# A change to a kernel

A Trainium2 kernel in raw Bass. Each change is traced through the code before it is run; then its result is given, and at the end why.

## The inputs

From the reference program:

~~~python
kernel_name = 'mk_recurrent_d1_jaxref_r8_d548a4'
~~~

The reference program's inputs, by name, type and shape:

~~~text
L0_attn_X: float32 [4, 1024, 128]
L0_attn_Wq: float32 [128, 1024]
L0_attn_Wk: float32 [128, 1024]
L0_attn_Wv: float32 [128, 1024]
L0_attn_Wpost: float32 [1024, 128]
L0_ffn_weight: float32 [128, 128]
L0_ffn_bias: float32 [128]
~~~

## The kernel

This version passes the check below. Parts that the changes do not touch are left out, as marked.

~~~python
from contextlib import ExitStack
import concourse.bass as bass
from concourse import mybir
def gated_attention_kernel(nc, x, wq, wk, wv, wpost, ffn_w, ffn_b, ident_in, neg_eye_in, out):
    F32, F32R = mybir.dt.float32, mybir.dt.float32r
    ALU, ACT, AX = mybir.AluOpType, mybir.ActivationFunctionType, mybir.AxisListType
    P = 128
    B, S, D = x.shape
    HD = wq.shape[1]
    DH = 64
    HP = HD // (2 * DH)
    NP = B * HP
    NT = B * S // P
    KT = S // P
    HALF = 512
    NS = 2 * NP
    QT = HALF // P
    NB = S // P
    QBK = 4
    LN_EPS, Q_EPS, Q_MAX, QB = 1e-5, 1e-30, 7.5, 32
    xn_d = nc.dram_tensor("xn_scratch", (NT, P, D), F32, kind="Internal").ap()
    gate_d = nc.dram_tensor("gate_scratch", (NT, P, D), F32, kind="Internal").ap()
    att_d = nc.dram_tensor("att_scratch", (NP, P, S), F32, kind="Internal").ap()
    x_t = x.rearrange("b (t p) d -> p (b t) d", p=P)
    out_t = out.rearrange("b (t p) d -> p (b t) d", p=P)
    xn_t = xn_d.rearrange("t p d -> p t d")
    gate_t = gate_d.rearrange("t p d -> p t d")
    def extras(s, r):
        n, half = s // 2, s % 2
        before, behind = [], []
        if half == 0:
            if n + 1 < NP and r < 2:
                before.append(("qk"[r], n + 1, 0))
                behind.append(("qk"[r], n + 1, 1))
            if r == 2 and n > 0:
                behind.append(("turn_x", n - 1))
            if r == 3 and n > 0:
                before.append(("ffn", n - 1))
        else:
            if n + 1 < NP and r == 0:
                before.append(("v", n + 1, 0))
                behind.append(("v", n + 1, 1))
            if r == 1 and n == 0:
                before.append(("w",))
            if r == 1 and n % HP in (4, 5) and n // HP + 1 < B:
                behind.append(("x", n // HP + 1, n % HP - 4))
        if r == 2 - half and s > 0:
            before.append(("den", s - 1))
        if r == 2 and half == 1:
            before.append(("quant", n))
        if r == 3 and s + 1 < NS:
            behind.append(("turn", s + 1))
        return before, behind
    FILLS = [("v", 0, 0), ("v", 0, 1), ("turn", 0)]
# ... lines 55 to 61 left out
    own = [slice(0, DH), slice(DH, P)]
    halves = (slice(0, HALF), slice(HALF, S))
    with ExitStack() as ctx:
        sb = lambda n, s, d=F32: ctx.enter_context(nc.sbuf_tensor(n, s, d))
        sem = lambda n: ctx.enter_context(nc.semaphore(n))
        w_q, w_k, w_v = (sb(f"w_{n}", [P, HD]) for n in "qkv")
        xT = [sb(f"xTs{b}", [P, S]) for b in range(B)]
        q_hi, q_lo, k_hi, k_lo = ([sb(f"{n}{z}", [P, S], F32R) for z in (0, 1)] for n in ("q_hi", "q_lo", "k_hi", "k_lo"))
        max_rows = [sb(f"max_rows{z}", [P, HALF], F32R) for z in (0, 1)]
        ones_r = sb("ones_r", [P, P], F32R)
        vals = [sb(f"vals{z}", [P, KT, P]) for z in (0, 1)]
        probs = [sb(f"probs{k}", [P, 2, HALF]) for k in range(KT)]
        prob_sum = [sb(f"prob_sum{z}", [P, 2, HALF]) for z in (0, 1)]
        raw = [sb(f"raw{z}", [P, HALF]) for z in (0, 1)]
        inv = [sb(f"inv_sum{z}", [P, HALF]) for z in (0, 1)]
        att = [sb(f"att{z}", [P, HALF]) for z in (0, 1)]
        half_maxes = sb("half_maxes", [P, 2, QT, 2])
        maxes = sb("maxes", [P, 2, DH])
        ident = sb("ident2", [P, P])
        ones = sb("ones", [P, DH])
        neg_eye = sb("neg_eye", [P, QT])
        x_in = sb("x_in", [P, NB, D])
        squares = sb("squares", [P, NB, D])
        xn = [sb(f"xn{b}", [P, NB, D]) for b in range(B)]
# ... lines 86 to 93 left out
        ffn_wT = sb("ffn_wT", [P, D])
        quant_T = sb("quant_T", [P, D])
        bias = sb("bias", [P, D])
        gate = [sb(f"gate{z}", [P, D]) for z in (0, 1)]
        scores = [ctx.enter_context(nc.psum_tensor(f"scores{u}", [P, 2, HALF], F32)) for u in (0, 1)]
        acc = ctx.enter_context(nc.psum_tensor("acc", [P, HALF], F32))
        peaks = ctx.enter_context(nc.psum_tensor("peaks", [P, 2, HALF], F32))
        extra = ctx.enter_context(nc.psum_tensor("extra", [P, HALF], F32))
# ... lines 102 to 104 left out
        x0_loaded = [sem(f"x0_loaded{k}") for k in (0, 1)]
        summed, means_ready, squared, centred = sem("summed"), sem("means_ready"), sem("squared"), sem("centred")
        var_summed, var_ready, root_ready = sem("var_summed"), sem("var_ready"), sem("root_ready")
        inverse_ready, refined, xn_ready, ln_saved = sem("inverse_ready"), sem("refined"), sem("xn_ready"), sem("ln_saved")
        block_maxima, block_scales, block_inverses = sem("block_maxima"), sem("block_scales"), sem("block_inverses")
        xT_ready = sem("xT_ready")
        blocks_step, unscaled, quant_step, w_quantised = sem("blocks_step"), sem("unscaled"), sem("quant_step"), sem("w_quantised")
        gate_stored = [sem(f"gate_stored{z}") for z in (0, 1)]
        consts_set = sem("consts_set")
        first_filled = sem("first_filled")
        extra_filled, extra_read = sem("extra_filled"), sem("extra_read")
# ... lines 116 to 118 left out
        scores_ready, probs_ready, probs_summed = sem("scores_ready"), sem("probs_ready"), sem("probs_summed")
        pv_done, acc_read = sem("pv_done"), sem("acc_read")
        inverted, normalised = sem("inverted"), sem("normalised")
        stored = [sem(f"stored{z}") for z in (0, 1)]
        block = ctx.enter_context(nc.Block())
        N_SET = 5
        first = {("x", 0, 0): scores[0][:, 0, :], ("q", 0, 0): acc[:, :], ("k", 0, 0): extra[:, :],
                 ("x", 0, 1): scores[0][:, 1, :], ("q", 0, 1): scores[1][:, 0, :], ("k", 0, 1): scores[1][:, 1, :]}
        FIRST = list(first)
        FIRST_PEAKS = (0, 2, 4, 6, 1, 3, 5, 7)
        parts = [(0, 0, NB // 2), (0, NB // 2, NB // 2)] + [(b, 0, NB) for b in range(1, B)]
        def part_of(b, k):
            return k if b == 0 else b + 1
        def high_number(use):
            name, n, half = use
            return 4 * n + 1 + ("qk".index(name) + 2 * half if n == 0 else 2 * "qk".index(name) + half)
        def above(eng, s, value):
            if value > 0:
                eng.wait_ge(s, value)
        def is_filled(eng, use):
            if use in first:
                eng.wait_ge(first_filled, FIRST.index(use) + 1)
            else:
                eng.wait_ge(extra_filled, fill_number[use] + 1)
        def bank(use):
            return first.get(use, extra[:, :])
        def is_read(eng, use):
            eng.wait_ge(extra_read, number[use] + 1)
        @block.sync
        def _(sp):
            def load_x(b):
                sp.dma_start(x_in[:, :, :], x[b].rearrange("(t p) d -> p t d", p=P)).then_inc(x_loaded, 16)
            def save_xn(b):
                sp.wait_ge(xn_ready, 2 * b + 2)
                sp.dma_start(xn_d[b * NB:(b + 1) * NB, :, :].rearrange("t p d -> p t d"), xn[b][:, :, :]).then_inc(ln_saved, 16)
            for k in (0, 1):
                ts = slice(k * NB // 2, (k + 1) * NB // 2)
                sp.dma_start(x_in[:, ts, :], x[0].rearrange("(t p) d -> p t d", p=P)[:, ts, :]).then_inc(x0_loaded[k], 16)
            for w, src in ((w_q, wq), (w_k, wk), (w_v, wv)):
                sp.dma_start(w[:, 0:P], src[:, 0:P]).then_inc(w0_loaded, 16)
            sp.dma_start(ffn_in[:, :], ffn_w).then_inc(ffn_w_loaded, 16)
            sp.dma_start(ident[:, :], ident_in).then_inc(ident_loaded, 16)
            for w, src in ((w_q, wq), (w_k, wk), (w_v, wv)):
                sp.dma_start(w[:, P:HD], src[:, P:HD]).then_inc(w_loaded, 16)
            sp.dma_start(neg_eye[:, :], neg_eye_in).then_inc(consts_loaded, 16)
            sp.dma_start(bias[:, :], ffn_b.rearrange("(a d) -> a d", a=1).broadcast_to([P, D])).then_inc(consts_loaded, 16)
            save_xn(0)
            load_x(1)
            def store_gate(t):
                is_read(sp, ("ffn", t))
                sp.dma_start(gate_d[t, :, :], gate[t % 2][:, :]).then_inc(gate_stored[t % 2], 16)
            def store_att(s):
                sp.wait_ge(normalised, s + 1)
                sp.dma_start(att_d[s // 2, :, halves[s % 2]], att[s % 2][:, :]).then_inc(stored[s % 2], 16)
            for s in range(NS):
                n, half = s // 2, s % 2
                if half == 1 and n % HP == 4 and n // HP + 1 < B:
                    save_xn(n // HP + 1)
                    if n // HP + 2 < B:
                        load_x(n // HP + 2)
                if s > 1:
                    store_att(s - 2)
                if half == 0 and n > 0:
                    store_gate(n - 1)
            store_att(NS - 2)
            store_att(NS - 1)
            store_gate(NP - 1)
            for z in (0, 1):
                sp.wait_ge(stored[z], 16 * NP)
                sp.wait_ge(gate_stored[z], 16 * NP // 2)
            sp.wait_ge(ln_saved, 16 * B)
        @block.tensor
        def _(pe):
            mm = nc.tensor.matmul
            col = [(0, 0), (0, DH)]
            row = [(0, 0), (DH, 0)]
            def fill(use):
                if use in first:
                    return first[use], first_filled
                above(pe, extra_read, number[use])
                return extra[:, :], extra_filled
            def has_xT(b, half):
                if b == 0:
                    pe.wait_ge(xT_ready, half + 1)
                else:
                    is_read(pe, ("x", b, 1))
            def project(use):
                name, n, half = use
                z, at = n % 2, (n % HP) * P
                w, filled = fill(use)
                pe.wait_ge(w_loaded if n > 0 else w0_loaded, 48)
                has_xT(n // HP, half)
                weights = w_q if name == "q" else w_k
                for h in (0, 1):
                    last = mm(w[own[h], :], weights[:, at + h * DH:at + (h + 1) * DH], xT[n // HP][:, halves[half]],
                              start=True, stop=True, tile_position=col[h])
                last.then_inc(filled, 1)
            def project_v(use):
                _, n, half = use
                at = (n % HP) * P
                w, filled = fill(use)
                pe.wait_ge(w_loaded if n > 0 else w0_loaded, 48)
                has_xT(n // HP, 1)
                for t in range(QT):
# ... lines 223 to 241 left out
            def turn(use):
                w, filled = fill(use)
                pe.wait_ge(maxima_ready, use[1] + 1)
                for h in (0, 1):
                    last = mm(w[own[h], 0:P], maxes[:, h, :], ident[:, :], start=True, stop=True, tile_position=col[h])
                last.then_inc(filled, 1)
# ... lines 248 to 254 left out
            def ffn(use):
                w, filled = fill(use)
                is_read(pe, ("turn_x", use[1]))
                mm(w[:, 0:D], quant_T[:, :], ffn_wT[:, :], start=True, stop=True).then_inc(filled, 1)
            def run(use):
                kind = use[0]
                if kind in ("q", "k"):
                    project(use)
                elif kind == "v":
                    project_v(use)
                elif kind == "x":
                    transpose_x(use)
                elif kind == "den":
                    sums(use)
                elif kind == "turn":
                    turn(use)
                elif kind == "turn_x":
                    turn_square(use, quant[use[1] % 2][:, :])
                elif kind == "quant":
                    pass
                elif kind == "w":
                    turn_square(use, ffn_wq[:, :])
                else:
                    ffn(use)
# ... lines 279 to 306 left out
            def weigh(s, j):
                if j == 0:
                    above(pe, acc_read, s)
                    is_read(pe, ("v", s // 2, 1))
                pe.wait_ge(probs_ready, 8 * s + j + 1)
                for h in (0, 1):
                    last = mm(acc[own[h], :], vals[(s // 2) % 2][:, j, own[h]], probs[j][:, h, :],
                              start=(j == 0), stop=(j == KT - 1), tile_position=col[h])
                last.then_inc(pv_done, 1)
# ... lines 316 to 359 left out
                        run(use)
            weigh(NS - 1, 6)
            weigh(NS - 1, 7)
            for use in (("den", NS - 1), ("turn_x", NP - 1), ("ffn", NP - 1)):
                run(use)
        @block.scalar
        def _(act):
            sa = nc.scalar
            def negate_means(p):
                b, t0, nt = parts[p]
                act.wait_ge(summed, p + 1)
                sa.activation(stats[:, 5, b, t0:t0 + nt], stats[:, 0, b, t0:t0 + nt], ACT.Copy, scale=-1.0 / D).then_inc(means_ready, 1)
            def centre(p):
                b, t0, nt = parts[p]
                act.wait_ge(means_ready, p + 1)
                for t in range(t0, t0 + nt):
                    last = sa.activation(x_in[:, t, :], x_in[:, t, :], ACT.Identity, bias=stats[:, 5, b, t:t + 1])
                last.then_inc(centred, 1)
            def square(p):
                b, t0, nt = parts[p]
                act.wait_ge(centred, p + 1)
                sa.activation(squares[:, t0:t0 + nt, :], x_in[:, t0:t0 + nt, :], ACT.Square).then_inc(squared, 1)
            def root(p):
                b, t0, nt = parts[p]
                act.wait_ge(var_summed, p + 1)
                var = stats[:, 1, b, t0:t0 + nt]
                sa.activation(var, var, ACT.Identity, scale=1.0 / D, bias=eps[:, :]).then_inc(var_ready, 1)
                act.wait_ge(var_ready, p + 1)
                sa.activation(stats[:, 2, b, t0:t0 + nt], var, ACT.Sqrt).then_inc(root_ready, 1)
            def scale_rows(b, part):
                act.wait_ge(refined, 4 * part_of(b, 0) + 4)
                for t in range(4 * part, 4 * part + 4):
                    last = sa.activation(xn[b][:, t, :], x_in[:, t, :], ACT.Copy, scale=stats[:, 3, b, t:t + 1])
                last.then_inc(xn_ready, 1)
            def unscale(t):
                act.wait_ge(block_inverses, t // NB + 1)
                act.wait_ge(extra_read, number["quant", t])
                for c in range(QBK):
                    last = sa.activation(extra[:, 2 * P + c * QB:2 * P + (c + 1) * QB], xn[t // NB][:, t % NB, c * QB:(c + 1) * QB],
                                         ACT.Copy, scale=blk_inv[:, t, c:c + 1])
                last.then_inc(unscaled, 1)
            def copy_xT(use):
                _, b, half = use
                is_filled(act, use)
                sa.copy(xT[b][:, halves[half]], bank(use)).then_inc(xT_ready, 1)
            def copy_xT_later(use):
                _, b, half = use
                is_filled(act, use)
                sa.copy(xT[b][:, halves[half]], bank(use)).then_inc(extra_read, 1)
            def high(use):
                name, n, half = use
                is_filled(act, use)
                dst = (q_hi if name == "q" else k_hi)[n % 2]
                sa.copy(dst[:, halves[half]], bank(use)).then_inc(highs_ready, 1)
            def copy_v(use):
                _, n, half = use
                is_filled(act, use)
                sa.copy(vals[n % 2][:, half * QT:(half + 1) * QT, :].rearrange("p t e -> p (t e)"), bank(use)).then_inc(extra_read, 1)
            def copy_sums(s):
                above(act, normalised, s - 1)
                is_filled(act, ("den", s))
                sa.copy(inv[s % 2][:, :], extra[:, :]).then_inc(extra_read, 1)
            def copy_square(use, dst):
                is_filled(act, use)
                sa.copy(dst[:, :], extra[:, 0:P]).then_inc(extra_read, 1)
            def copy_acc(s):
                act.wait_ge(pv_done, 8 * s + 8)
                above(act, normalised, s - 1)
                sa.copy(raw[s % 2][:, :], acc[:, :]).then_inc(acc_read, 1)
            def exps(s, j):
                act.wait_ge(scores_ready, 8 * s + j + 1)
                if s > 0:
                    act.wait_ge(pv_done, 8 * (s - 1) + j + 1)
                    act.wait_ge(probs_summed, 7 * (s - 1) + max(1, j))
                sa.activation(probs[j][:, :, :], scores[j % 2][:, :, :], ACT.Exp, scale=DH ** -0.5).then_inc(probs_ready, 1)
# ... lines 435 to 447 left out
            for s in range(NS):
# ... lines 449 to 451 left out
                for r in range(4):
# ... lines 453 to 479 left out
                            copy_square(("turn_x", n - 1), quant_T)
                    if half == 1 and r == 1:
                        unscale(n)
                    if later < B:
                        if half == 0 and r == 3 and n % HP == 2:
                            negate_means(part_of(later, 0))
                            centre(part_of(later, 0))
# ... lines 487 to 490 left out
                        if half == 1 and r > 1 and n % HP == 3:
                            scale_rows(later, r - 2)
            copy_acc(NS - 1)
            copy_sums(NS - 1)
            copy_square(("turn_x", NP - 1), quant_T)
        @block.gpsimd
        def _(pool):
            gp = nc.gpsimd
            gp.memset(ones[:, :], 1.0).then_inc(consts_set, 1)
            gp.memset(ones_r[:, :].bitcast(F32), 1.0).then_inc(consts_set, 1)
            gp.memset(maxes[:, :, :], 0.0).then_inc(consts_set, 1)
            gp.memset(exponent[:, :].bitcast(mybir.dt.int32), 0x7F800000).then_inc(consts_set, 1)
            gp.memset(eps[:, :], LN_EPS).then_inc(consts_set, 1)
            def normalise(s):
                pool.wait_ge(inverted, 4 * s + 4)
                pool.wait_ge(acc_read, s + 1)
                above(pool, stored[s % 2], 16 * (s // 2))
                gp.tensor_tensor(att[s % 2][:, :], raw[s % 2][:, :], inv[s % 2][:, :], ALU.mult).then_inc(normalised, 1)
            def refine(p):
                b, t0, nt = parts[p]
                var, r, t = (stats[:, k, b, t0:t0 + nt] for k in (1, 3, 4))
                pool.wait_ge(inverse_ready, p + 1)
                gp.tensor_tensor(t, r, r, ALU.mult).then_inc(refined, 1)
                pool.wait_ge(refined, 4 * p + 1)
                gp.tensor_tensor(t, t, var, ALU.mult).then_inc(refined, 1)
                pool.wait_ge(refined, 4 * p + 2)
                gp.tensor_scalar(t, t, -0.5, 1.5, ALU.mult, ALU.add).then_inc(refined, 1)
                pool.wait_ge(refined, 4 * p + 3)
                gp.tensor_tensor(r, r, t, ALU.mult).then_inc(refined, 1)
            def floor_blocks(b):
                blocks = blk_max[:, b * NB:(b + 1) * NB, :]
                pool.wait_ge(block_maxima, b + 1)
                gp.tensor_scalar(blocks, blocks, 1.0 / Q_MAX, Q_EPS, ALU.mult, ALU.max).then_inc(block_scales, 1)
            refine(0)
            refine(1)
            for s in range(NS):
                later = s // 2 // HP + 1
                for j in range(1, KT):
                    if s == 0 and j == 7:
                        floor_blocks(0)
                    if later < B and s % 2 == 1:
                        if s // 2 % HP == 3 and j == 5:
                            refine(part_of(later, 0))
                        if s // 2 % HP == 4 and j == 7:
                            floor_blocks(later)
                    pool.wait_ge(probs_ready, 8 * s + j + 1)
                    if j == 1 and s > 1:
                        is_filled(pool, ("den", s - 2))
                    if j > 1:
                        pool.wait_ge(probs_summed, 7 * s + j - 1)
                    before = probs[0] if j == 1 else prob_sum[s % 2]
                    gp.tensor_tensor(prob_sum[s % 2][:, :, :], before[:, :, :], probs[j][:, :, :], ALU.add).then_inc(probs_summed, 1)
                    if j == 5 and s > 1:
                        normalise(s - 2)
            normalise(NS - 2)
            normalise(NS - 1)
        @block.vector
        def _(dve):
# ... lines 549 to 556 left out
            def sum_squares(p):
                b, t0, nt = parts[p]
                dve.wait_ge(squared, p + 1)
                v.tensor_reduce(stats[:, 1, b, t0:t0 + nt], squares[:, t0:t0 + nt, :], AX.X, ALU.add).then_inc(var_summed, 1)
            def invert_root(p):
                b, t0, nt = parts[p]
                dve.wait_ge(root_ready, p + 1)
                v.reciprocal(stats[:, 3, b, t0:t0 + nt], stats[:, 2, b, t0:t0 + nt]).then_inc(inverse_ready, 1)
            def centre_first(p):
                _, t0, nt = parts[p]
                rows = x_in[:, t0:t0 + nt, :]
                dve.wait_ge(means_ready, p + 1)
                v.tensor_tensor(rows, rows, stats[:, 5, 0, t0:t0 + nt].unsqueeze(2).broadcast_to([P, nt, D]), ALU.add).then_inc(centred, 1)
            def scale_first(p):
                _, t0, nt = parts[p]
                dve.wait_ge(refined, 4 * p + 4)
                v.tensor_tensor(xn[0][:, t0:t0 + nt, :], x_in[:, t0:t0 + nt, :],
                                stats[:, 3, 0, t0:t0 + nt].unsqueeze(2).broadcast_to([P, nt, D]), ALU.mult).then_inc(xn_ready, 1)
            def block_max(b):
                dve.wait_ge(xn_ready, 2 * b + 2)
                v.tensor_reduce(blk_max[:, b * NB:(b + 1) * NB, :].rearrange("p t c -> p (t c)"),
                                xn[b][:, :, :].rearrange("p t (c q) -> p (t c) q", q=QB), AX.X, ALU.max,
                                apply_absolute_value=True).then_inc(block_maxima, 1)
            def block_inverse(b):
                ts = slice(b * NB, (b + 1) * NB)
                dve.wait_ge(block_scales, b + 1)
                v.reciprocal(blk_inv[:, ts, :], blk_max[:, ts, :]).then_inc(block_inverses, 1)
            n_blocks = [0]
            def block_step(ins):
                n_blocks[0] += 1
                ins.then_inc(blocks_step, 1)
                dve.wait_ge(blocks_step, n_blocks[0])
            def blocks_w():
                dve.wait_ge(ffn_w_loaded, 16)
                block_step(v.tensor_reduce(blk_max[:, NT, :], ffn_in[:, :].rearrange("p (c q) -> p c q", q=QB), AX.X, ALU.max,
                                           apply_absolute_value=True))
                block_step(v.tensor_scalar(blk_max[:, NT, :], blk_max[:, NT, :], 1.0 / Q_MAX, Q_EPS, ALU.mult, ALU.max))
                block_step(v.reciprocal(blk_inv[:, NT, :], blk_max[:, NT, :]))
            def quantise(before, part, src, dst, q, g, tile, done_sem):
# ... lines 596 to 599 left out
                def step(ins):
                    ins.then_inc(quant_step, 1)
                    done[0] = done[0] + 1
                    dve.wait_ge(quant_step, done[0])
                h, f = (t[:, :] for t in tmp)
                BIG = 1.5 * 2.0 ** 24
# ... lines 606 to 612 left out
                else:
# ... lines 614 to 616 left out
                    step(v.scalar_tensor_tensor(g, q, -2.0, f, ALU.mult, ALU.add))
                    v.tensor_tensor(blocked(dst), blocked(g), spread(blk_max), ALU.mult).then_inc(done_sem, 1)
            def quantise_tile(t, part):
                if part == 0:
                    dve.wait_ge(unscaled, t + 1)
                quantise(9 + 8 * t, part, None, quant[t % 2][:, :], extra[:, 2 * P:3 * P], extra[:, 3 * P:4 * P],
                         t, extra_read)
            def gate_argument(t):
                is_filled(dve, ("ffn", t))
                above(dve, gate_stored[t % 2], 16 * (t // 2))
                v.tensor_tensor(gate[t % 2][:, :], extra[:, 0:D], bias[:, :], ALU.add).then_inc(extra_read, 1)
            def low(use):
                name, n, half = use
                z, cols = n % 2, halves[half]
                dve.wait_ge(highs_ready, high_number(use))
                hi, lo = (q_hi, q_lo) if name == "q" else (k_hi, k_lo)
                v.tensor_tensor(lo[z][:, cols], bank(use), hi[z][:, cols], ALU.subtract
                                ).then_inc(lows_ready if use in first else extra_read, 1)
            def reduce_peaks(s, f):
                dve.wait_ge(peaks_filled, 8 * s + f + 1)
                v.tensor_reduce(half_maxes[:, :, f // 2, f % 2], peaks[:, :, :], AX.X, ALU.max).then_inc(peaks_read, 1)
            def join_maxima(s):
                dve.wait_ge(peaks_read, 8 * s + 8)
                v.tensor_reduce(maxes[:, :, 0:QT], half_maxes[:, :, :, :], AX.X, ALU.max).then_inc(maxima_ready, 1)
            def spread_rows(s):
                is_filled(dve, ("turn", s))
                v.tensor_tensor(max_rows[s % 2][:, :].rearrange("r (k p) -> r k p", k=QT),
                                extra[:, 0:P].unsqueeze(1).broadcast_to([P, QT, P]),
                                neg_eye[:, :].unsqueeze(2).broadcast_to([P, QT, P]), ALU.mult).then_inc(extra_read, 1)
            def invert(s, c):
                if c == 0:
                    is_read(dve, ("den", s))
                cols = slice(c * P, (c + 1) * P)
                v.reciprocal(inv[s % 2][:, cols], inv[s % 2][:, cols]).then_inc(inverted, 1)
            def first_reduce(i):
                f = FIRST_PEAKS[i]
                dve.wait_ge(peaks_filled, i + 1)
                v.tensor_reduce(half_maxes[:, :, f // 2, f % 2], (peaks if i % 2 == 0 else scores[0])[:, :, :], AX.X, ALU.max
                                ).then_inc(peaks_read, 1)
# ... lines 656 to 719 left out
                    if r == 3 and next_step:
                        join_maxima(s + 1)
                        spread_rows(s + 1)
            for s in (NS - 2, NS - 1):
                for c in range(4):
                    invert(s, c)
            gate_argument(NP - 1)
    with ExitStack() as ctx:
        sb = lambda n, s, d=F32: ctx.enter_context(nc.sbuf_tensor(n, s, d))
        sem = lambda n: ctx.enter_context(nc.semaphore(n))
        TC = HALF // P
        NC = NT // TC
        NL = 4
        HL = HP // NL
        assert S == 2 * HALF
        att_in = [sb(f"att_in{z}", [P, HP, HALF]) for z in (0, 1)]
        gel = [sb(f"gelu{z}", [P, HP, HALF]) for z in (0, 1)]
        wp = sb("wp", [P, HP, D])
        gate_in, gate_out = sb("gate_in", [P, NT, D]), sb("gate_out", [P, NT, D])
        xs, xns, os = ([sb(f"{n}{z}", [P, TC, D]) for z in (0, 1)] for n in ("x_res", "xn_res", "res"))
        pp = [ctx.enter_context(nc.psum_tensor(f"post{z}", [P, HALF], F32)) for z in (0, 1)]
        wp_loaded, gate_loaded, gate_done = sem("wp_loaded"), sem("gate_loaded"), sem("gate_done")
        att_loaded = [[sem(f"att_loaded{z}{k}") for k in range(NL)] for z in (0, 1)]
        rest_loaded = [sem(f"rest_loaded{z}") for z in (0, 1)]
        gelu_done, post_done, result_done = sem("gelu_done"), sem("post_done"), sem("result_done")
        res_step = sem("res_step")
        written = [sem(f"written{z}") for z in (0, 1)]
        block = ctx.enter_context(nc.Block())
        @block.sync
        def _(sp):
            sp.dma_start(gate_in[:, :, :], gate_t).then_inc(gate_loaded, 16)
            for c in range(NC):
                z, i = c % 2, c // 2
                for k in range(NL):
                    if c > 1:
                        sp.wait_ge(gelu_done, c * NL + (k + 1 - 2 * NL))
                    sp.dma_start(att_in[z][:, k * HL:(k + 1) * HL, :],
                                 att_d[i * HP + k * HL:i * HP + (k + 1) * HL, :, z * HALF:(z + 1) * HALF].rearrange("h p s -> p h s")
                                 ).then_inc(att_loaded[z][k], 16)
                if c == 0:
                    sp.dma_start(wp[:, :, :], wpost.rearrange("(h p) d -> p h d", p=P)).then_inc(wp_loaded, 16)
                if c > 1:
                    sp.wait_ge(result_done, c - 1)
                for dst, src in ((xs, x_t), (xns, xn_t)):
                    sp.dma_start(dst[z][:, :, :], src[:, c * TC:(c + 1) * TC, :]).then_inc(rest_loaded[z], 16)
        @block.scalar
        def _(act):
            act.wait_ge(gate_loaded, 16)
            nc.scalar.activation(gate_out[:, :, :], gate_in[:, :, :], ACT.Silu).then_inc(gate_done, 1)
            for c in range(NC):
                z, i = c % 2, c // 2
                if c > 1:
                    act.wait_ge(post_done, c - 1)
                for k in range(NL):
                    act.wait_ge(att_loaded[z][k], i * 16 + 16)
                    hs = slice(k * HL, (k + 1) * HL)
                    nc.scalar.activation(gel[z][:, hs, :], att_in[z][:, hs, :], ACT.Gelu).then_inc(gelu_done, 1)
        @block.tensor
        def _(pe):
            pe.wait_ge(wp_loaded, 16)
            for c in range(NC):
                z = c % 2
                pe.wait_ge(gelu_done, c * NL + NL)
                if c > 1:
                    pe.wait_ge(result_done, c - 1)
                for t in range(TC):
                    for h in range(HP):
                        last = nc.tensor.matmul(pp[z][:, t * D:(t + 1) * D], gel[z][:, h, t * P:(t + 1) * P], wp[:, h, :],
                                                start=(h == 0), stop=(h == HP - 1))
                last.then_inc(post_done, 1)
        @block.vector
        def _(dve):
            v = nc.vector
            dve.wait_ge(gate_done, 1)
            for c in range(NC):
                z, i = c % 2, c // 2
                dve.wait_ge(post_done, c + 1)
                dve.wait_ge(rest_loaded[z], i * 32 + 32)
                if c > 1:
                    dve.wait_ge(written[z], i * 16)
                o = os[z][:, :, :]
                v.tensor_tensor(o, pp[z][:, :].rearrange("p (t d) -> p t d", d=D), xns[z][:, :, :], ALU.add).then_inc(res_step, 1)
                dve.wait_ge(res_step, c * 2 + 1)
                v.tensor_tensor(o, o, gate_out[:, c * TC:(c + 1) * TC, :], ALU.mult).then_inc(res_step, 1)
                dve.wait_ge(res_step, c * 2 + 2)
                v.tensor_tensor(o, o, xs[z][:, :, :], ALU.add).then_inc(result_done, 1)
        @block.gpsimd
        def _(pool):
            for c in range(NC):
                z = c % 2
                pool.wait_ge(result_done, c + 1)
                pool.dma_start(out_t[:, c * TC:(c + 1) * TC, :], os[z][:, :, :]).then_inc(written[z], 16)
            for z in (0, 1):
                pool.wait_ge(written[z], 16 * NC // 2)
_INS = ["L0_attn_X", "L0_attn_Wq", "L0_attn_Wk", "L0_attn_Wv", "L0_attn_Wpost", "L0_ffn_weight", "L0_ffn_bias"]
def kernel(**inputs):
    import numpy as np
    import concourse.bacc as bacc
    from concourse.bass_utils import run_bass_kernel_spmd
    nc = bacc.Bacc("TRN2", target_bir_lowering=False, num_devices=1)
    arrays, args = {}, []
    def add(name, a):
        arrays[name] = a
        args.append(nc.dram_tensor(name, a.shape, mybir.dt.from_np(a.dtype), kind="ExternalInput").ap())
    for name in _INS:
        add(f"in_{name}", np.ascontiguousarray(inputs[name]))
    add("identity", np.eye(128, dtype=np.float32))
    add("neg_identity", -np.tile(np.eye(64, 4, dtype=np.float32), (2, 1)))
    out = nc.dram_tensor("out_dram", inputs["L0_attn_X"].shape, mybir.dt.float32, kind="ExternalOutput").ap()
    gated_attention_kernel(nc, *args, out)
    r = run_bass_kernel_spmd(nc, [arrays], core_ids=[0])
    return r.results[0]["out_dram"]
~~~

## The check

Each version is built for the chip and then run in the instruction-level simulator with its race detector on. The run must end, and the outputs must be finite and agree with the reference within bounds. A version can fail by a data race, a semaphore race, a deadlock, NaN or inf, wrong values, a read of memory that it has not written, or a refusal by the build. The simulator fills memory that was never written with NaN and refuses most reads of bytes that still belong to an earlier tile.

## Change 1, to the kernel above

~~~diff
--- before.py
+++ after.py
@@ -18,13 +18,9 @@
     NB = S // P
     QBK = 4
     LN_EPS, Q_EPS, Q_MAX, QB = 1e-5, 1e-30, 7.5, 32
-    xn_d = nc.dram_tensor("xn_scratch", (NT, P, D), F32, kind="Internal").ap()
-    gate_d = nc.dram_tensor("gate_scratch", (NT, P, D), F32, kind="Internal").ap()
     att_d = nc.dram_tensor("att_scratch", (NP, P, S), F32, kind="Internal").ap()
     x_t = x.rearrange("b (t p) d -> p (b t) d", p=P)
     out_t = out.rearrange("b (t p) d -> p (b t) d", p=P)
-    xn_t = xn_d.rearrange("t p d -> p t d")
-    gate_t = gate_d.rearrange("t p d -> p t d")
     def extras(s, r):
         n, half = s // 2, s % 2
         before, behind = [], []
@@ -66,15 +62,21 @@
         sem = lambda n: ctx.enter_context(nc.semaphore(n))
         w_q, w_k, w_v = (sb(f"w_{n}", [P, HD]) for n in "qkv")
         xT = [sb(f"xTs{b}", [P, S]) for b in range(B)]
-        q_hi, q_lo, k_hi, k_lo = ([sb(f"{n}{z}", [P, S], F32R) for z in (0, 1)] for n in ("q_hi", "q_lo", "k_hi", "k_lo"))
-        max_rows = [sb(f"max_rows{z}", [P, HALF], F32R) for z in (0, 1)]
+        with ExitStack() as rounded:
+            sbr = lambda n, s: rounded.enter_context(nc.sbuf_tensor(n, s, F32R))
+            q_hi, q_lo = ([sbr(f"{n}{z}", [P, S]) for z in (0, 1)] for n in ("q_hi", "q_lo"))
+            k_hi, k_lo = ([sbr(f"{n}{z}", [P, S]) for z in (0, 1)] for n in ("k_hi", "k_lo"))
+            max_rows = [sbr(f"max_rows{z}", [P, HALF]) for z in (0, 1)]
+        q_hi_back, q_lo_back, k_hi_back = ([sb(f"{n}_back{z}", [P, S]) for z in (0, 1)] for n in ("q_hi", "q_lo", "k_hi"))
+        k_lo_back = [sb(f"k_lo_back{z}", [P, S]) for z in (0, 1)]
+        rows_back = [sb(f"rows_back{z}", [P, HALF]) for z in (0, 1)]
         ones_r = sb("ones_r", [P, P], F32R)
         vals = [sb(f"vals{z}", [P, KT, P]) for z in (0, 1)]
         probs = [sb(f"probs{k}", [P, 2, HALF]) for k in range(KT)]
         prob_sum = [sb(f"prob_sum{z}", [P, 2, HALF]) for z in (0, 1)]
         raw = [sb(f"raw{z}", [P, HALF]) for z in (0, 1)]
         inv = [sb(f"inv_sum{z}", [P, HALF]) for z in (0, 1)]
-        att = [sb(f"att{z}", [P, HALF]) for z in (0, 1)]
+        att = [sb(f"att{k}", [P, S]) for k in range(HP)]
         half_maxes = sb("half_maxes", [P, 2, QT, 2])
         maxes = sb("maxes", [P, 2, DH])
         ident = sb("ident2", [P, P])
@@ -94,7 +96,17 @@
         ffn_wT = sb("ffn_wT", [P, D])
         quant_T = sb("quant_T", [P, D])
         bias = sb("bias", [P, D])
-        gate = [sb(f"gate{z}", [P, D]) for z in (0, 1)]
+        gate = sb("gate", [P, NT, D])
+        flat = lambda a: a[:, :, :].rearrange("p a b -> p (a b)")
+        back = [flat(x_in), flat(squares), xT[0][:, :], xT[1][:, :], xT[2][:, :], xT[3][:, :], w_q[:, :], w_k[:, :],
+                q_hi_back[0][:, :], q_lo_back[0][:, :], k_hi_back[0][:, :], k_lo_back[0][:, :],
+                flat(vals[0]), q_hi_back[1][:, :], q_lo_back[1][:, :], k_hi_back[1][:, :]]
+        back += [flat(probs[k]) for k in range(KT)]
+        home = back + [att[k][:, :] for k in range(HP)]
+        wp = w_v[:, :].rearrange("p (h d) -> p h d", d=D)
+        x_back = [rows_back[0][:, :], rows_back[1][:, :], k_lo_back[1][:, 0:HALF], k_lo_back[1][:, HALF:S], raw[0][:, :], inv[0][:, :], raw[1][:, :], inv[1][:, :]]
+        TC = HALF // P
+        NC = NT // TC
         scores = [ctx.enter_context(nc.psum_tensor(f"scores{u}", [P, 2, HALF], F32)) for u in (0, 1)]
         acc = ctx.enter_context(nc.psum_tensor("acc", [P, HALF], F32))
         peaks = ctx.enter_context(nc.psum_tensor("peaks", [P, 2, HALF], F32))
@@ -105,11 +117,14 @@
         x0_loaded = [sem(f"x0_loaded{k}") for k in (0, 1)]
         summed, means_ready, squared, centred = sem("summed"), sem("means_ready"), sem("squared"), sem("centred")
         var_summed, var_ready, root_ready = sem("var_summed"), sem("var_ready"), sem("root_ready")
-        inverse_ready, refined, xn_ready, ln_saved = sem("inverse_ready"), sem("refined"), sem("xn_ready"), sem("ln_saved")
+        inverse_ready, refined, xn_ready = sem("inverse_ready"), sem("refined"), sem("xn_ready")
         block_maxima, block_scales, block_inverses = sem("block_maxima"), sem("block_scales"), sem("block_inverses")
         xT_ready = sem("xT_ready")
         blocks_step, unscaled, quant_step, w_quantised = sem("blocks_step"), sem("unscaled"), sem("quant_step"), sem("w_quantised")
-        gate_stored = [sem(f"gate_stored{z}") for z in (0, 1)]
+        att_loaded = [sem(f"att_loaded{k}") for k in range(NP - HP)]
+        x_loaded_back = [sem(f"x_loaded_back{c}") for c in range(NC)]
+        wp_loaded, gated, gelu_done = sem("wp_loaded"), sem("gated"), sem("gelu_done")
+        post_done, post_read, res_step, result_done, written = (sem(k) for k in ("post_done", "post_read", "res_step", "result_done", "written"))
         consts_set = sem("consts_set")
         first_filled = sem("first_filled")
         extra_filled, extra_read = sem("extra_filled"), sem("extra_read")
@@ -148,9 +163,6 @@
         def _(sp):
             def load_x(b):
                 sp.dma_start(x_in[:, :, :], x[b].rearrange("(t p) d -> p t d", p=P)).then_inc(x_loaded, 16)
-            def save_xn(b):
-                sp.wait_ge(xn_ready, 2 * b + 2)
-                sp.dma_start(xn_d[b * NB:(b + 1) * NB, :, :].rearrange("t p d -> p t d"), xn[b][:, :, :]).then_inc(ln_saved, 16)
             for k in (0, 1):
                 ts = slice(k * NB // 2, (k + 1) * NB // 2)
                 sp.dma_start(x_in[:, ts, :], x[0].rearrange("(t p) d -> p t d", p=P)[:, ts, :]).then_inc(x0_loaded[k], 16)
@@ -162,31 +174,52 @@
                 sp.dma_start(w[:, P:HD], src[:, P:HD]).then_inc(w_loaded, 16)
             sp.dma_start(neg_eye[:, :], neg_eye_in).then_inc(consts_loaded, 16)
             sp.dma_start(bias[:, :], ffn_b.rearrange("(a d) -> a d", a=1).broadcast_to([P, D])).then_inc(consts_loaded, 16)
-            save_xn(0)
-            load_x(1)
-            def store_gate(t):
-                is_read(sp, ("ffn", t))
-                sp.dma_start(gate_d[t, :, :], gate[t % 2][:, :]).then_inc(gate_stored[t % 2], 16)
+            def load_next_x(b):
+                sp.wait_ge(xn_ready, 2 * b)
+                load_x(b)
             def store_att(s):
+                p, cols = s // 2, halves[s % 2]
                 sp.wait_ge(normalised, s + 1)
-                sp.dma_start(att_d[s // 2, :, halves[s % 2]], att[s % 2][:, :]).then_inc(stored[s % 2], 16)
-            for s in range(NS):
+                sp.dma_start(att_d[p, :, cols], att[p % HP][:, cols]).then_inc(stored[s % 2], 16)
+            def load_att(p):
+                sp.dma_start(home[p], att_d[p, :, :]).then_inc(att_loaded[p], 16)
+            def load_x_back(c):
+                sp.dma_start(x_back[c].rearrange("p (t d) -> p t d", d=D), x_t[:, c * TC:(c + 1) * TC, :]).then_inc(x_loaded_back[c], 16)
+            load_next_x(1)
+            for s in range(2, 2 * (NP - HP) + 2):
                 n, half = s // 2, s % 2
-                if half == 1 and n % HP == 4 and n // HP + 1 < B:
-                    save_xn(n // HP + 1)
-                    if n // HP + 2 < B:
-                        load_x(n // HP + 2)
-                if s > 1:
-                    store_att(s - 2)
-                if half == 0 and n > 0:
-                    store_gate(n - 1)
-            store_att(NS - 2)
-            store_att(NS - 1)
-            store_gate(NP - 1)
+                if half == 1 and n % HP == 4 and n // HP + 2 < B:
+                    load_next_x(n // HP + 2)
+                store_att(s - 2)
             for z in (0, 1):
-                sp.wait_ge(stored[z], 16 * NP)
-                sp.wait_ge(gate_stored[z], 16 * NP // 2)
-            sp.wait_ge(ln_saved, 16 * B)
+                sp.wait_ge(stored[z], 16 * (NP - HP))
+            is_filled(sp, ("v", NP - 1, 1))
+            sp.wait_ge(var_summed, part_of(B - 1, 0) + 1)
+            for p in range(HP):
+                load_att(p)
+            sp.dma_start(wp, wpost.rearrange("(h p) d -> p h d", p=P)).then_inc(wp_loaded, 16)
+            sp.wait_ge(scores_ready, KT * (NS - 2))
+            sp.wait_ge(pv_done, KT * (NS - 2))
+            for p in range(HP, HP + 5):
+                load_att(p)
+            sp.wait_ge(scores_ready, KT * NS)
+            for c in (0, 1):
+                load_x_back(c)
+            for p in range(HP + 5, 2 * HP):
+                load_att(p)
+            sp.wait_ge(pv_done, KT * NS)
+            sp.wait_ge(probs_summed, (KT - 1) * NS)
+            for p in range(2 * HP, 3 * HP):
+                load_att(p)
+            for c in (2, 3):
+                load_x_back(c)
+            sp.wait_ge(normalised, NS)
+            for c in range(4, NC):
+                load_x_back(c)
+            for c in range(NC):
+                sp.wait_ge(result_done, c + 1)
+                sp.dma_start(out_t[:, c * TC:(c + 1) * TC, :], xn[c // 2][:, c % 2 * TC:(c % 2 + 1) * TC, :]).then_inc(written, 16)
+            sp.wait_ge(written, 16 * NC)
         @block.tensor
         def _(pe):
             mm = nc.tensor.matmul
@@ -360,8 +393,29 @@
                         run(use)
             weigh(NS - 1, 6)
             weigh(NS - 1, 7)
+            def post(p, half):
+                b, h = p // HP, p % HP
+                for t in range(TC):
+                    for i in (0, 1):
+                        tokens = half * HALF + t * P + i * DH
+                        last = mm(scores[b % 2][own[i], half, t * D:(t + 1) * D], home[p][:, tokens:tokens + DH], wp[:, h, :],
+                                  start=(h == 0), stop=(h == HP - 1), tile_position=col[i])
+                if h == HP - 1:
+                    last.then_inc(post_done, 1)
+            pe.wait_ge(wp_loaded, 16)
+            pe.wait_ge(probs_ready, KT * NS)
+            for p in range(HP):
+                pe.wait_ge(gelu_done, p + 1)
+                for half in (0, 1):
+                    post(p, half)
             for use in (("den", NS - 1), ("turn_x", NP - 1), ("ffn", NP - 1)):
                 run(use)
+            for b in range(1, B):
+                for half in (0, 1):
+                    above(pe, post_read, 2 * b + half - 3)
+                    for p in range(b * HP, (b + 1) * HP):
+                        pe.wait_ge(gelu_done, p + 1)
+                        post(p, half)
         @block.scalar
         def _(act):
             sa = nc.scalar
@@ -398,6 +452,16 @@
                     last = sa.activation(extra[:, 2 * P + c * QB:2 * P + (c + 1) * QB], xn[t // NB][:, t % NB, c * QB:(c + 1) * QB],
                                          ACT.Copy, scale=blk_inv[:, t, c:c + 1])
                 last.then_inc(unscaled, 1)
+            def gates(b):
+                for t in range(b * NB, (b + 1) * NB):
+                    is_read(act, ("ffn", t))
+                sa.activation(gate[:, b * NB:(b + 1) * NB, :], gate[:, b * NB:(b + 1) * NB, :], ACT.Silu).then_inc(gated, 1)
+            def gelu(p):
+                if p < NP - HP:
+                    act.wait_ge(att_loaded[p], 16)
+                else:
+                    act.wait_ge(normalised, 2 * p + 2)
+                sa.activation(home[p], home[p], ACT.Gelu).then_inc(gelu_done, 1)
             def copy_xT(use):
                 _, b, half = use
                 is_filled(act, use)
@@ -480,6 +544,8 @@
                             copy_square(("turn_x", n - 1), quant_T)
                     if half == 1 and r == 1:
                         unscale(n)
+                    if half == 0 and r == 3 and n % HP == 1 and n > 1:
+                        gates(n // HP - 1)
                     if later < B:
                         if half == 0 and r == 3 and n % HP == 2:
                             negate_means(part_of(later, 0))
@@ -491,8 +557,15 @@
                         if half == 1 and r > 1 and n % HP == 3:
                             scale_rows(later, r - 2)
             copy_acc(NS - 1)
+            for p in range(HP):
+                gelu(p)
             copy_sums(NS - 1)
             copy_square(("turn_x", NP - 1), quant_T)
+            for p in range(HP, 2 * HP):
+                gelu(p)
+            gates(B - 1)
+            for p in range(2 * HP, NP):
+                gelu(p)
         @block.gpsimd
         def _(pool):
             gp = nc.gpsimd
@@ -504,8 +577,9 @@
             def normalise(s):
                 pool.wait_ge(inverted, 4 * s + 4)
                 pool.wait_ge(acc_read, s + 1)
-                above(pool, stored[s % 2], 16 * (s // 2))
-                gp.tensor_tensor(att[s % 2][:, :], raw[s % 2][:, :], inv[s % 2][:, :], ALU.mult).then_inc(normalised, 1)
+                p = s // 2
+                above(pool, stored[s % 2], 16 * (p - HP + 1))
+                gp.tensor_tensor(att[p % HP][:, halves[s % 2]], raw[s % 2][:, :], inv[s % 2][:, :], ALU.mult).then_inc(normalised, 1)
             def refine(p):
                 b, t0, nt = parts[p]
                 var, r, t = (stats[:, k, b, t0:t0 + nt] for k in (1, 3, 4))
@@ -623,8 +697,7 @@
                          t, extra_read)
             def gate_argument(t):
                 is_filled(dve, ("ffn", t))
-                above(dve, gate_stored[t % 2], 16 * (t // 2))
-                v.tensor_tensor(gate[t % 2][:, :], extra[:, 0:D], bias[:, :], ALU.add).then_inc(extra_read, 1)
+                v.tensor_tensor(gate[:, t, :], extra[:, 0:D], bias[:, :], ALU.add).then_inc(extra_read, 1)
             def low(use):
                 name, n, half = use
                 z, cols = n % 2, halves[half]
@@ -720,97 +793,27 @@
                     if r == 3 and next_step:
                         join_maxima(s + 1)
                         spread_rows(s + 1)
-            for s in (NS - 2, NS - 1):
-                for c in range(4):
-                    invert(s, c)
+            def result(c):
+                b, half = c // 2, c % 2
+                rows = xn[b][:, half * TC:(half + 1) * TC, :]
+                as_rows = lambda a: a.rearrange("p (t d) -> p t d", d=D)
+                dve.wait_ge(post_done, c + 1)
+                v.tensor_tensor(rows, as_rows(scores[b % 2][:, half, :]), rows, ALU.add).then_inc(post_read, 1)
+                dve.wait_ge(post_read, c + 1)
+                dve.wait_ge(gated, b + 1)
+                v.tensor_tensor(rows, rows, gate[:, c * TC:(c + 1) * TC, :], ALU.mult).then_inc(res_step, 1)
+                dve.wait_ge(res_step, c + 1)
+                dve.wait_ge(x_loaded_back[c], 16)
+                v.tensor_tensor(rows, rows, as_rows(x_back[c]), ALU.add).then_inc(result_done, 1)
+            for c in range(4):
+                invert(NS - 2, c)
+            for c in (0, 1):
+                result(c)
+            for c in range(4):
+                invert(NS - 1, c)
             gate_argument(NP - 1)
-    with ExitStack() as ctx:
-        sb = lambda n, s, d=F32: ctx.enter_context(nc.sbuf_tensor(n, s, d))
-        sem = lambda n: ctx.enter_context(nc.semaphore(n))
-        TC = HALF // P
-        NC = NT // TC
-        NL = 4
-        HL = HP // NL
-        assert S == 2 * HALF
-        att_in = [sb(f"att_in{z}", [P, HP, HALF]) for z in (0, 1)]
-        gel = [sb(f"gelu{z}", [P, HP, HALF]) for z in (0, 1)]
-        wp = sb("wp", [P, HP, D])
-        gate_in, gate_out = sb("gate_in", [P, NT, D]), sb("gate_out", [P, NT, D])
-        xs, xns, os = ([sb(f"{n}{z}", [P, TC, D]) for z in (0, 1)] for n in ("x_res", "xn_res", "res"))
-        pp = [ctx.enter_context(nc.psum_tensor(f"post{z}", [P, HALF], F32)) for z in (0, 1)]
-        wp_loaded, gate_loaded, gate_done = sem("wp_loaded"), sem("gate_loaded"), sem("gate_done")
-        att_loaded = [[sem(f"att_loaded{z}{k}") for k in range(NL)] for z in (0, 1)]
-        rest_loaded = [sem(f"rest_loaded{z}") for z in (0, 1)]
-        gelu_done, post_done, result_done = sem("gelu_done"), sem("post_done"), sem("result_done")
-        res_step = sem("res_step")
-        written = [sem(f"written{z}") for z in (0, 1)]
-        block = ctx.enter_context(nc.Block())
-        @block.sync
-        def _(sp):
-            sp.dma_start(gate_in[:, :, :], gate_t).then_inc(gate_loaded, 16)
-            for c in range(NC):
-                z, i = c % 2, c // 2
-                for k in range(NL):
-                    if c > 1:
-                        sp.wait_ge(gelu_done, c * NL + (k + 1 - 2 * NL))
-                    sp.dma_start(att_in[z][:, k * HL:(k + 1) * HL, :],
-                                 att_d[i * HP + k * HL:i * HP + (k + 1) * HL, :, z * HALF:(z + 1) * HALF].rearrange("h p s -> p h s")
-                                 ).then_inc(att_loaded[z][k], 16)
-                if c == 0:
-                    sp.dma_start(wp[:, :, :], wpost.rearrange("(h p) d -> p h d", p=P)).then_inc(wp_loaded, 16)
-                if c > 1:
-                    sp.wait_ge(result_done, c - 1)
-                for dst, src in ((xs, x_t), (xns, xn_t)):
-                    sp.dma_start(dst[z][:, :, :], src[:, c * TC:(c + 1) * TC, :]).then_inc(rest_loaded[z], 16)
-        @block.scalar
-        def _(act):
-            act.wait_ge(gate_loaded, 16)
-            nc.scalar.activation(gate_out[:, :, :], gate_in[:, :, :], ACT.Silu).then_inc(gate_done, 1)
-            for c in range(NC):
-                z, i = c % 2, c // 2
-                if c > 1:
-                    act.wait_ge(post_done, c - 1)
-                for k in range(NL):
-                    act.wait_ge(att_loaded[z][k], i * 16 + 16)
-                    hs = slice(k * HL, (k + 1) * HL)
-                    nc.scalar.activation(gel[z][:, hs, :], att_in[z][:, hs, :], ACT.Gelu).then_inc(gelu_done, 1)
-        @block.tensor
-        def _(pe):
-            pe.wait_ge(wp_loaded, 16)
-            for c in range(NC):
-                z = c % 2
-                pe.wait_ge(gelu_done, c * NL + NL)
-                if c > 1:
-                    pe.wait_ge(result_done, c - 1)
-                for t in range(TC):
-                    for h in range(HP):
-                        last = nc.tensor.matmul(pp[z][:, t * D:(t + 1) * D], gel[z][:, h, t * P:(t + 1) * P], wp[:, h, :],
-                                                start=(h == 0), stop=(h == HP - 1))
-                last.then_inc(post_done, 1)
-        @block.vector
-        def _(dve):
-            v = nc.vector
-            dve.wait_ge(gate_done, 1)
-            for c in range(NC):
-                z, i = c % 2, c // 2
-                dve.wait_ge(post_done, c + 1)
-                dve.wait_ge(rest_loaded[z], i * 32 + 32)
-                if c > 1:
-                    dve.wait_ge(written[z], i * 16)
-                o = os[z][:, :, :]
-                v.tensor_tensor(o, pp[z][:, :].rearrange("p (t d) -> p t d", d=D), xns[z][:, :, :], ALU.add).then_inc(res_step, 1)
-                dve.wait_ge(res_step, c * 2 + 1)
-                v.tensor_tensor(o, o, gate_out[:, c * TC:(c + 1) * TC, :], ALU.mult).then_inc(res_step, 1)
-                dve.wait_ge(res_step, c * 2 + 2)
-                v.tensor_tensor(o, o, xs[z][:, :, :], ALU.add).then_inc(result_done, 1)
-        @block.gpsimd
-        def _(pool):
-            for c in range(NC):
-                z = c % 2
-                pool.wait_ge(result_done, c + 1)
-                pool.dma_start(out_t[:, c * TC:(c + 1) * TC, :], os[z][:, :, :]).then_inc(written[z], 16)
-            for z in (0, 1):
-                pool.wait_ge(written[z], 16 * NC // 2)
+            for c in range(2, NC):
+                result(c)
 _INS = ["L0_attn_X", "L0_attn_Wq", "L0_attn_Wk", "L0_attn_Wv", "L0_attn_Wpost", "L0_ffn_weight", "L0_ffn_bias"]
 def kernel(**inputs):
     import numpy as np
~~~

### Trace

1. The diff in order.
 - DRAM scratch: `xn_d`, `gate_d`, `xn_t` and `gate_t` go; only `att_d` stays.
 - SBUF: the rounded q/k tensors and `max_rows` move into an inner `ExitStack`, followed by F32 `_back` tensors. `att` becomes 8 of [P, S] and `gate` becomes [P, NT, D]. `home`, `wp` and `x_back` are views of old buffers.
 - Semaphores: `ln_saved` and `gate_stored` go; `att_loaded[24]`, `x_loaded_back[8]`, `wp_loaded`, `gated`, `gelu_done`, `post_done`, `post_read`, `res_step`, `result_done` and `written` come in.
 - Sync: new store loop, reloads, output stores.
 - Tensor: `post(p, half)` accumulates into `scores[b % 2]`.
 - Scalar: `gates`, `gelu`. Pool: `normalise` writes `att[p % HP]`. Vector: `gate_argument` into `gate[:, t, :]`, new `result(c)`.
 - The whole second phase goes, with its waits on `att_loaded`, `gelu_done`, `post_done`, `rest_loaded` and `written`.

2. Sizes. The lists fit S = 1024, HP = 8, B = 4, D = 128: NP = 32, NT = 32, NS = 64, KT = 8, QT = TC = 4, NC = 8. `back` has 16 + 8 = 24 entries and `home` has 32. Each is 1024 floats wide. `x_back` has 8 entries of 512 floats. Printed SBUF tensors come to about 195 KiB per partition. Lines 86 to 93 are left out, so the total cannot be formed.

3. Do the `_back` tensors cover the rounded ones? Ten tensors are made and released, then ten of the same sizes are made in the same order (q_hi, q_lo, k_hi, k_lo, rows). If released space is reused in order, they coincide name by name. The later waits are written for exactly that. If it were not reused, the views would be independent memory and no hazard would arise, only space.

4. Reloads 0 to 7 go into `x_in`, `squares`, `xT[0..3]`, `w_q`, `w_k`. Sync waits `is_filled(sp, ("v", NP - 1, 1))`. That use is queued at s = 61, r = 0, after q and k of pair 31 at s = 60. The fill of v(31, 1) needs `has_xT(3, 1)`, so xn[3], so `scale_rows(3, ...)` has finished with `x_in`. `var_summed >= part_of(3, 0) + 1 = 5` covers the last read of `squares`. `wp` over `w_v` is safe by the same v wait.

5. Reloads 8 to 12 cover q/k of z = 0 and `vals[0]`. `scores_ready >= 8 * 62 = 496` and `pv_done >= 496` cover s = 60 and 61, the last steps of pair 30. Reloads 13 to 15 and x_back 0 to 3 follow `scores_ready >= 512`. Probs are reloaded after `pv_done >= 512` and `probs_summed >= 7 * 64 = 448`. raw and inv are overwritten after `normalised >= 64`. Each last printed reader is covered.

6. Can the tail deadlock? Scalar: copy_acc(63), gelu 0..7, copy_sums(63), copy_square, gelu 8..15, gates(3), gelu 16..31. Tensor: weigh(63, 7), post of pairs 0..7, then den(63), turn_x(31), ffn(31), then b = 1..3. Vector: invert(62), result 0 and 1, invert(63), gate_argument(31), results 2..7. copy_sums(63) needs `normalised >= 62`, which earlier inverts allow. result(0) needs post_done 1, gated 1 (issued at n = 9) and x_back 0, requested once scores end. Of the posts, den(63) stands behind only those of batch 0. Output stores wait until normalised 64, which invert(63) and acc_read 64 supply. No cycle appears among printed lines.

7. Does `post` start before readers leave `scores`? `pe.wait_ge(probs_ready, KT * NS)` = 512 covers every `exps`. For b = 2, half 0 waits post_read 1 and half 1 waits 2; for b = 3 the values are 3 and 4. Each names the `result` that read the same bank. For b = 1, bank `scores[1]` is covered by probs_ready 512.

8. `normalise` at p = 8 waits `stored[0] >= 16 * (8 - 8 + 1) = 16`. Can other increments meet it? Stores of pairs 0..7 for that half all increment `stored[0]`, and `store_att` waits only on `normalised`. The old wait of 16 * (s // 2) forced each earlier store home; this one lets up to eight be outstanding. The Trainium skill, in "DMA: Bandwidth & Descriptors", says DMAs sharing a semaphore in flight can fill each other's count and completion is not FIFO. At p = 31 the value 384 equals all 24 stores, but intermediate values are ambiguous. This is a real weakness, which bites only if an old store is still incomplete many steps later or if the detector judges the sharing itself.

9. Does the accumulation in `post` hold? The order for b = 0 is p = h outer, half, then t = 0..3, then i = 0, 1. The matmul writes `scores[0][own[i], half, t * D:(t + 1) * D]`, with `start=(h == 0)`. One half is 512 fp32 = one 2 KiB bank, so four t groups share a bank, and own[0] covers quadrants 0 and 1 for all four.
 - h = 0, t = 0, i = 0: start, bits set on columns 0..127.
 - h = 0, t = 1, i = 0: start again in the same bank and quadrants. "PSUM — Partial Sum Buffer" in the Trainium skill says such a flag clears the bits across the whole bank for those quadrants, keeping data. Columns 0..127 now have clear bits.
 - t = 2 and t = 3 do likewise; afterwards only columns 384..511 are set.
 - h = 1, t = 0, no start: bits clear, so it overwrites and head pair 0 is lost. The same happens to t = 1 and t = 2. At t = 3 it adds.
 - h = 2..7 accumulate, since the bits were set at h = 1.

10. Could i = 0 and i = 1 separate this? They use different quadrants, so they do not disturb each other, but each repeats the loss. For b = 1..3 the p loop is inside half, yet t still runs inside each p, so all eight chunks have the fault. The removed loop ran `for t` outside `for h`, closing each group before the next start; `weigh` has a single column group per quadrant, so it is not affected.

11. What reaches the output? For t = 0, 1, 2 of each chunk, 7 of 8 head-pair contributions are summed. `result` adds xn, multiplies by the gate and adds x, so three quarters of the rows miss a finite term. Nothing is unwritten or NaN.

12. Remaining places. Gates: `gates(n // HP - 1)` at n = 9, 17, 25 comes after the ffn of t = 7, 15, 23; Silu is in place with `is_read` waits. `result` writes xn[b] after its earlier consumers, and its three steps are chained by post_read, res_step and result_done. GpSimd touches no PSUM.

13. Weighing. The lost first head pair in step 9 is certain on every schedule and finite. The shared `stored` count in step 8 is only possible as damage, though a strict detector could report it first. Forecast: wrong values, with a semaphore race as the main alternative.

Verdict before the run: it gives wrong values (chance of passing: 6 in 100).

### Result

The version failed with a semaphore race.

~~~text
SemaphoreRace: Pool (I-14616) waits for semaphore $182 stored0 >= 16, which can be met by SP (I-67) (incremented it to 16) and also by SP (I-97) (incremented it to 128): on hardware the wait may pass after either.
~~~

## Trying a fix

Step 8 found this. Pool's `stored0 >= 16` is the p = 8 wait for pair 0's store; SP I-67 is that store, and I-97, reaching 128, is the eighth. `store_att` must order each store after the previous one on that semaphore, which also keeps eight att buffers.

~~~diff
--- before.py
+++ after.py
@@ -180,4 +180,5 @@
             def store_att(s):
                 p, cols = s // 2, halves[s % 2]
+                above(sp, stored[s % 2], 16 * p)
                 sp.wait_ge(normalised, s + 1)
                 sp.dma_start(att_d[p, :, cols], att[p % HP][:, cols]).then_inc(stored[s % 2], 16)
~~~

With SP waiting for 16 * p before store p, every increment past a Pool threshold is ordered after the increments that the threshold counts, so the race closes. SP waits only for its own earlier DMAs, so no cycle arises, and no semaphore or buffer is added. The total of 384 still holds. The larger risk is the fault of step 9 in `post`, where repeated starts in one bank may drop the first head pair and give wrong values. Chance of passing: 35 in 100.

The patched version stopped with an error in the simulator.

~~~text
RuntimeError: I-10335: start=True matmul into scores0 clears the has_written bits of its PSUM bank on partitions 0-63 while an accumulation group is still open there (no stop=True yet): that group's next start=False matmul would overwrite its partial sums instead of accumulating
~~~

### A second try, on top of the first

The first fault is gone: the `stored0` race no longer shows, and a fault that it hid appears, the one of step 9. The message names a `start=True` matmul into `scores0` on partitions 0-63, that is `own[0]`. In `post(0, half)`, t = 0 opens a group with h = 0 and `stop=False`; t = 1 then starts in the same 512-float bank before h = 7 closes the first. Change 1 brought this in by putting t inside the head pair. The repair must close each column group before the next start in that bank and quadrants, for every b. Looping t and i outside h does so, as the removed phase did for t, once `gelu_done` covers the whole batch.

~~~diff
--- before.py
+++ after.py
@@ -395,19 +395,17 @@
             weigh(NS - 1, 6)
             weigh(NS - 1, 7)
-            def post(p, half):
-                b, h = p // HP, p % HP
+            def post(b, half):
+                pe.wait_ge(gelu_done, (b + 1) * HP)
                 for t in range(TC):
                     for i in (0, 1):
                         tokens = half * HALF + t * P + i * DH
-                        last = mm(scores[b % 2][own[i], half, t * D:(t + 1) * D], home[p][:, tokens:tokens + DH], wp[:, h, :],
-                                  start=(h == 0), stop=(h == HP - 1), tile_position=col[i])
-                if h == HP - 1:
-                    last.then_inc(post_done, 1)
+                        for h in range(HP):
+                            last = mm(scores[b % 2][own[i], half, t * D:(t + 1) * D], home[b * HP + h][:, tokens:tokens + DH], wp[:, h, :],
+                                      start=(h == 0), stop=(h == HP - 1), tile_position=col[i])
+                last.then_inc(post_done, 1)
             pe.wait_ge(wp_loaded, 16)
             pe.wait_ge(probs_ready, KT * NS)
-            for p in range(HP):
-                pe.wait_ge(gelu_done, p + 1)
-                for half in (0, 1):
-                    post(p, half)
+            for half in (0, 1):
+                post(0, half)
             for use in (("den", NS - 1), ("turn_x", NP - 1), ("ffn", NP - 1)):
                 run(use)
@@ -415,7 +413,5 @@
                 for half in (0, 1):
                     above(pe, post_read, 2 * b + half - 3)
-                    for p in range(b * HP, (b + 1) * HP):
-                        pe.wait_ge(gelu_done, p + 1)
-                        post(p, half)
+                    post(b, half)
         @block.scalar
         def _(act):
~~~

Each group now runs h = 0 to 7 and stops before the next one starts, so a start clears bits only of finished sums, whose data stays. `post_done` still reaches 8, one per half. Waiting for 8 * (b + 1) Gelus adds no cycle, since the first eight need nothing from the Tensor work behind `post(0, half)`. What remains is a later race in the reloads or over the reused space, which partly rests on left-out lines. Chance of passing: 74 in 100.

The patched version passed the check.

The pass confirms that both reported faults are gone; the patched version was not run on a chip. It cures them but adds more order than needed. Stores of one parity now go one at a time on Sync, giving up the several outstanding stores. `post(b, half)` waits for all eight Gelus of its batch, giving up the overlap of batch 0's products with its Gelus. The `post` hunks passed only together with the `stored` line.

## Why change 1 failed

The Trainium skill's "DMA: Bandwidth & Descriptors" gives the first rule: DMAs in flight on one semaphore can fill each other's count. Sixteen mixed engine completions do not prove that pair 0 has left `att[0]`. Pool could then overwrite it under the store, so a chip can be harmed too. Among DMAs like these, an extra increment is safe only when it is ordered after the wait or after the increments that the wait counted. The old wait of `16 * (s // 2)` counted every earlier store of that parity, and the next store had to wait for the `normalised` behind it.

The second rule is from "PSUM — Partial Sum Buffer": a start clears the written-bits of the whole bank over the quadrants written, so a group still open there overwrites its partial sum at its next matmul. The removed loop closed each t group before starting the next.

The trace in hindsight. Step 8 found the place and cited the right rule, but it assumed that the count fails only "if an old store is still incomplete many steps later or if the detector judges the sharing itself". Step 13 then ranked it below the accumulation fault. The check prints a race detector among its tests, and that question is about ordering, not likely delay. Evaluating `16 * (p - HP + 1)` at p = 8 against the eight half-0 stores already permitted by `normalised` gives 16 against 128, with nothing ordering the later stores behind the first. That stands at s = 16, long before `post` begins.

Step 9 holds, and the second run bears it out. With the race gone, the simulator refused the start over an open group instead of letting the run end in the wrong values that the trace forecast. The patched version lacks this fault, because each group closes before the next start in its bank and quadrants.

To carry over. When a change lets more DMAs stay outstanding on one shared semaphore, compare each wait value with the total of all increments that can be issued by then; if the total is larger, and the extra increments are ordered neither after the wait nor after the increments that it counts, the wait identifies no particular DMA, however long ago that DMA was issued.
